# Filter layer, windowed path: message and relu tiles kept in PSUM, with the PE and Vector stages rescheduled around them

A Trainium2 kernel in raw Bass, reviewed for correctness before it was run.

## The reference

~~~python
import numpy as np
import jax
import jax.numpy as jnp
def _softmax(x, axis=-1):
    return jax.nn.softmax(x, axis=axis)
def _gelu(x):
    return jax.nn.gelu(x, approximate=True)
def _silu(x):
    return jax.nn.silu(x)
def _sigmoid(x):
    return jax.nn.sigmoid(x)
def _layernorm(x, axis=-1, eps=1e-05):
    m = jnp.mean(x, axis=axis, keepdims=True)
    v = jnp.var(x, axis=axis, keepdims=True)
    return (x - m) / jnp.sqrt(v + eps)
def _scatter_add(tgt, idx, src, axis=0):
    return tgt.at[idx].add(src)
def _segment_sum(src, seg, n):
    return jax.ops.segment_sum(src, seg, n)
kernel_name = 'mk_gnn_resnorm_d2_gnn_r8_122367'
def setup_inputs(seed: int=0):
    np.random.seed(seed)
    _w = jnp.asarray
    def _rec_inputs():
        import jax
        import jax.numpy as jnp
        _gk = jax.random.key(seed)
        x = -0.0003713 + 1 * jax.random.normal(jax.random.fold_in(_gk, 1), (12500, 128), jnp.float32)
        _s = jax.random.randint(jax.random.fold_in(_gk, 2), (200000,), 0, 12500, jnp.int32)
        _d = jax.random.randint(jax.random.fold_in(_gk, 3), (200000,), 0, 12500, jnp.int32)
        _loop = jnp.arange(12500, dtype=jnp.int32)
        src = jnp.concatenate([_s, _d, _loop])
        dst = jnp.concatenate([_d, _s, _loop])
        _o = jnp.argsort(dst, stable=True)
        src = src[_o]
        dst = dst[_o]
        edge_attr_32 = jax.random.uniform(jax.random.fold_in(_gk, 11), (412500, 32), jnp.float32, 0.0, 1)
        edge_weight = jax.random.uniform(jax.random.fold_in(_gk, 13), (412500,), jnp.float32, 0.0, 0.999999)
        return (x, src, dst, edge_attr_32, edge_weight)
    x, src, dst, edge_attr_32, edge_weight = _rec_inputs()
    def _L0_gnn_setup():
        import jax, jax.numpy as jnp
        import numpy as np
        LOG2 = float(np.log(2.0))
        def ssp(v):
            return jax.nn.softplus(v) - jnp.asarray(LOG2, v.dtype)
        key = jax.random.key(seed)
        ks = jax.random.split(key, 16)
        N, B, F, R, P = (12500, 128, 64, 32, 200000)
        inp = {'x': jax.random.normal(ks[0], (N, B), jnp.float32), 'f_ij': jax.random.uniform(ks[1], (P, R), jnp.float32), 'rcut_ij': jax.random.uniform(ks[2], (P,), jnp.float32), 'pairlist': jax.random.randint(ks[3], (2, P), 0, N, jnp.int64), 'w_in': jax.random.normal(ks[4], (B, F), jnp.float32) * (1.0 / np.sqrt(B)), 'b_in': jnp.zeros((F,), jnp.float32), 'w_f1': jax.random.normal(ks[5], (R, F), jnp.float32) * (1.0 / np.sqrt(R)), 'b_f1': jnp.zeros((F,), jnp.float32), 'w_f2': jax.random.normal(ks[6], (F, F), jnp.float32) * (1.0 / np.sqrt(F)), 'b_f2': jnp.zeros((F,), jnp.float32), 'w_o1': jax.random.normal(ks[7], (F, B), jnp.float32) * (1.0 / np.sqrt(F)), 'b_o1': jnp.zeros((B,), jnp.float32), 'w_o2': jax.random.normal(ks[8], (B, B), jnp.float32) * (1.0 / np.sqrt(B)), 'b_o2': jnp.zeros((B,), jnp.float32)}
        return inp
    _L0_gnn_all = _L0_gnn_setup()
    _L0_gnn_in = {k: v for k, v in _L0_gnn_all.items() if k in ('w_in', 'b_in', 'w_f1', 'b_f1', 'w_f2', 'b_f2', 'w_o1', 'b_o1', 'w_o2', 'b_o2')}
    del _L0_gnn_all
    def _L1_gnn_setup():
        import jax, jax.numpy as jnp
        import numpy as np
        N_NODES = 12500
        N_EDGES = 400000
        D_IN = 128
        D_OUT = 128
        BN_EPS = 1e-05
        key = jax.random.key(seed)
        k1, k2, k3, k4 = jax.random.split(key, 4)
        x = jax.random.normal(k1, (N_NODES, D_IN), dtype=jnp.float32)
        edge_index = jax.random.randint(k2, (2, N_EDGES), 0, N_NODES, dtype=jnp.int64)
        W = jax.random.normal(k3, (D_IN, D_OUT), dtype=jnp.float32) / np.sqrt(D_IN)
        b = jnp.zeros((D_OUT,), dtype=jnp.float32)
        gamma = jnp.ones((D_OUT,), dtype=jnp.float32)
        beta = jnp.zeros((D_OUT,), dtype=jnp.float32)
        return {'x': x, 'edge_index': edge_index, 'W': W, 'b': b, 'gamma': gamma, 'beta': beta}
    _L1_gnn_all = _L1_gnn_setup()
    _L1_gnn_in = {k: v for k, v in _L1_gnn_all.items() if k in ('W', 'b', 'gamma', 'beta')}
    del _L1_gnn_all
    return {'x': x, 'src': src, 'dst': dst, 'edge_attr_32': edge_attr_32, 'edge_weight': edge_weight, 'L0_gnn_w_in': _L0_gnn_in['w_in'], 'L0_gnn_b_in': _L0_gnn_in['b_in'], 'L0_gnn_w_f1': _L0_gnn_in['w_f1'], 'L0_gnn_b_f1': _L0_gnn_in['b_f1'], 'L0_gnn_w_f2': _L0_gnn_in['w_f2'], 'L0_gnn_b_f2': _L0_gnn_in['b_f2'], 'L0_gnn_w_o1': _L0_gnn_in['w_o1'], 'L0_gnn_b_o1': _L0_gnn_in['b_o1'], 'L0_gnn_w_o2': _L0_gnn_in['w_o2'], 'L0_gnn_b_o2': _L0_gnn_in['b_o2'], 'L1_gnn_W': _L1_gnn_in['W'], 'L1_gnn_b': _L1_gnn_in['b'], 'L1_gnn_gamma': _L1_gnn_in['gamma'], 'L1_gnn_beta': _L1_gnn_in['beta']}
def reference(x, src, dst, edge_attr_32, edge_weight, L0_gnn_w_in, L0_gnn_b_in, L0_gnn_w_f1, L0_gnn_b_f1, L0_gnn_w_f2, L0_gnn_b_f2, L0_gnn_w_o1, L0_gnn_b_o1, L0_gnn_w_o2, L0_gnn_b_o2, L1_gnn_W, L1_gnn_b, L1_gnn_gamma, L1_gnn_beta):
    import jax
    import jax.numpy as jnp
    def _L0_gnn_ref(x, f_ij, rcut_ij, pairlist, w_in, b_in, w_f1, b_f1, w_f2, b_f2, w_o1, b_o1, w_o2, b_o2):
        import jax, jax.numpy as jnp
        import numpy as np
        LOG2 = float(np.log(2.0))
        def ssp(v):
            return jax.nn.softplus(v) - jnp.asarray(LOG2, v.dtype)
        n_atoms = x.shape[0]
        h = x @ w_in + b_in
        Wij = ssp(f_ij @ w_f1 + b_f1) @ w_f2 + b_f2
        Wij = Wij * rcut_ij[:, None]
        idx_i, idx_j = (pairlist[0], pairlist[1])
        x_ij = h[idx_j] * Wij
        agg = jax.ops.segment_sum(x_ij, idx_i, num_segments=n_atoms)
        out = ssp(agg @ w_o1 + b_o1) @ w_o2 + b_o2
        return out
    def _L1_gnn_ref(x, edge_index, W, b, gamma, beta):
        import jax, jax.numpy as jnp
        import numpy as np
        N_NODES = 12500
        N_EDGES = 400000
        D_IN = 128
        D_OUT = 128
        BN_EPS = 1e-05
        N = x.shape[0]
        xw = x @ W
        loop = jnp.arange(N, dtype=edge_index.dtype)
        src = jnp.concatenate([edge_index[0], loop])
        dst = jnp.concatenate([edge_index[1], loop])
        deg = jax.ops.segment_sum(jnp.ones_like(dst, dtype=xw.dtype), dst, num_segments=N)
        dinv = jnp.where(deg > 0, jax.lax.rsqrt(deg), 0.0)
        norm = dinv[src] * dinv[dst]
        msg = xw[src] * norm[:, None]
        out = jax.ops.segment_sum(msg, dst, num_segments=N) + b
        mean = jnp.mean(out, axis=0)
        var = jnp.mean((out - mean) ** 2, axis=0)
        out = (out - mean) * jax.lax.rsqrt(var + BN_EPS) * gamma + beta
        return jax.nn.relu(out)
    edge_index = jnp.stack([src, dst])
    x = _layernorm(x + _L0_gnn_ref(x, edge_attr_32, edge_weight, edge_index, L0_gnn_w_in, L0_gnn_b_in, L0_gnn_w_f1, L0_gnn_b_f1, L0_gnn_w_f2, L0_gnn_b_f2, L0_gnn_w_o1, L0_gnn_b_o1, L0_gnn_w_o2, L0_gnn_b_o2), axis=-1)
    x = _layernorm(x + _L1_gnn_ref(x, edge_index, L1_gnn_W, L1_gnn_b, L1_gnn_gamma, L1_gnn_beta), axis=-1)
    return x
_drawn_inputs = setup_inputs
def setup_inputs(seed=0):
    import zlib
    import numpy as np
    out = dict(_drawn_inputs(seed))
    spreads = {'L0_gnn_b_in': (0.0, 0.1),
     'L0_gnn_b_f1': (0.0, 0.1),
     'L0_gnn_b_f2': (0.0, 0.1),
     'L0_gnn_b_o1': (0.0, 0.1),
     'L0_gnn_b_o2': (0.0, 0.1),
     'L1_gnn_b': (0.0, 0.1),
     'L1_gnn_gamma': (1.0, 0.2),
     'L1_gnn_beta': (0.0, 0.1)}
    factors = {}
    for name, (base, spread) in spreads.items():
        noise = np.random.default_rng([zlib.crc32(name.encode()), seed]).standard_normal(out[name].shape)
        drawn = base * np.exp(spread * noise) if base else spread * noise
        out[name] = jnp.asarray(drawn.astype(out[name].dtype))
    for name, factor in factors.items():
        out[name] = (out[name] * factor).astype(out[name].dtype)
    return out
~~~

## The kernel before

This version passed the check below.

Parts that the change does not touch are left out, as marked.

~~~python
from contextlib import ExitStack
import concourse.bass as bass
from concourse import mybir
F32 = mybir.dt.float32
BF16 = mybir.dt.bfloat16
I32 = mybir.dt.int32
U32 = mybir.dt.uint32
F16 = mybir.dt.float16
ALU = mybir.AluOpType
ACT = mybir.ActivationFunctionType
AX = mybir.AxisListType
P = 128
N, E = 12500, 412500
D, F, R = 128, 64, 32
J = 8
GE = J * P
G = -(-E // GE)
SEEN = G * GE - E
GC = -(-G // P)
GPAD = 416
PAD_NODE = N
TRASH = N + 1
NT = 99 * P
K = 4
NP, NC = 125, 100
B = 4
NB = NC // B
BW = B * NP
LN_EPS = BN_EPS = 1e-5
ZERO_COLS = 1056
ZEROED = 48
BIG = 33084
WORK = 11808
HI = -(-(N + 1) // P)
HALF = HI // 2
CHUNK = 512
TILES = CHUNK // P
SLOTS = 20
GB = 3
CB = GB * GE // CHUNK
NBT = 67
DENSE = NBT * GB
KP = 3
NPG = G - DENSE
KEEN = NPG - KP * NBT
FIRST = ((-10, 9), (-6, 7), (0, 7), (2, 8))
SIDE = SLOTS // 2
SHIFT = 512 - HALF
NBK = HI
BT = 36
BROWS = BT * P
FULL = 3840
HOLE = BROWS - FULL
LAST = FULL // HOLE + 1
PUT = (4 + LAST) // 2
EARLY, LATER = 6, 9
SEG = (13, 8)
SEG_AT = (0, 13 * P)
REST_AT = sum(SEG) * P
REST = BT - sum(SEG)
SEG_FROM = (201, 299)
WIDE = 112
X_USED = 5858
MROW = 3 * F + 2
HA, HB = 13, 8
HG = 32
HN = 13
HPADS = (HG * HN - G) * GE
# ... lines 69 to 104 left out
INPUTS = {"x": "x", "src": "src", "dst": "dst", "edge_attr": "edge_attr_32", "edge_weight": "edge_weight",
# ... lines 106 to 109 left out
class Memory:
    def __init__(self, nc, ctx):
        def sb(name, shape, dt=F32):
            return ctx.enter_context(nc.sbuf_tensor(name, shape, dt))
        self.h_tab = nc.dram_tensor("h_tab", [NT, F], F32)
        self.h_parts = nc.dram_tensor("h_parts", [NT, 3 * F], BF16)
        self.y_tab = nc.dram_tensor("y_tab", [NT, D], F32)
        self.y_parts = nc.dram_tensor("y_parts", [NT, 3 * D], BF16)
        self.x1_tab = nc.dram_tensor("x1_tab", [N, D], F32)
        self.agg_tab = [nc.dram_tensor(f"agg_tab{k}", [NT, F], F32) for k in range(K)]
        self.agg_sum = nc.dram_tensor("agg_sum", [NT, F], F32)
        self.agg_parts = nc.dram_tensor("agg_parts", [NBK * P, 2 * F], F32)
        self.msg_tab = nc.dram_tensor("msg_tab", [NBK * BROWS, MROW], BF16)
        self.out_tab = [nc.dram_tensor(f"out_tab{k}", [NT, D], F32) for k in range(K)]
        self.src_hl = nc.dram_tensor("src_hl", [GC * P, 2, GE], BF16)
        self.dst_hl = nc.dram_tensor("dst_hl", [GC * P, 2, GE], BF16)
        self.deg_tab = nc.dram_tensor("deg_tab", [2, NT], F32)
        self.dinv_tab = nc.dram_tensor("dinv_tab", [N], F32)
# ... lines 128 to 138 left out
        self.ps = ctx.enter_context(nc.psum_tensor("ps", [P, 8, 512], F32))
# ... lines 140 to 179 left out
        self.pick = [self.big[:, a:a + 512].bitcast(BF16) for a in (31232, 31744)]
        self.rows = self.big[:, 32256:32640]
        self.place_one = self.big[:, 32640:32768]
        self.place = self.big[:, 32768:32768 + NBT]
# ... lines 184 to 192 left out
        self.scattered = [ctx.enter_context(nc.semaphore(f"rows_scattered{s}")) for s in range(2)]
        self.agg_added = [ctx.enter_context(nc.semaphore(f"agg_added{k}")) for k in range(K)]
        self.out_added = [ctx.enter_context(nc.semaphore(f"out_added{k}")) for k in range(K)]
# ... lines 196 to 210 left out
def setup_stages(nc, m, io):
# ... lines 212 to 216 left out
    cols = {"src": m.srcF, "dst": m.dstF}
    rows = {"src": m.src_hl, "dst": m.dst_hl}
    hi_i = work[:, 0:1024].bitcast(I32)
    lo_i = work[:, 1024:2048].bitcast(I32)
# ... lines 221 to 268 left out
    with ExitStack() as ctx:
        def sem(name):
            sems.append(nc.alloc_semaphore(name="setup_" + name))
# ... lines 272 to 293 left out
        NW = 13
        hp_rows = m.h_parts[0:N, :].rearrange("(p c) d -> p (c d)", p=NP)
        @block.sync
        def _(sp):
# ... lines 298 to 310 left out
            for n in range(2 * GC):
                name, c = ("src", "dst")[n // GC], n % GC
                sp.wait_ge(s_hl, n + 1)
                sp.dma_start(rows[name][c * P:(c + 1) * P, :, :], hl[n % 2]).then_inc(s_hlst[n % 2], 16)
            sp.wait_ge(s_x, 32)
            sp.wait_ge(s_hlst[0], 16 * GC)
# ... lines 317 to 702 left out
    alone(SEG_FROM[1] + NBK - 1)
    loop(SEG_FROM[1] + NBK, n - 2)
    for g in (n - 2, n - 1, n):
        alone(g)
def filter_layer(nc, m, io):
    sems = filter_stages(nc, m, io)
    nc.clear_and_free_semaphores(sems)
    nc.all_engine_barrier()
def filter_stages(nc, m, io):
    ps, work = m.ps, m.work
    def slots(at, width, n=2):
        return [work[:, at + width * s:at + width * s + width] for s in range(n)]
    attr = slots(0, J * R)
    weight = slots(512, J)
    hwin = [v.bitcast(BF16) for v in slots(528, 3 * F // 2)]
    drow = [v[0:2, :].bitcast(BF16) for v in slots(720, GE // 2)]
    attrT = work[:, 1744:2000]
    log1p = work[:, 2000:2512]
    relu = work[:, 2512:3024]
    hid = slots(3024, 512)
    pick = [v.bitcast(BF16) for v in slots(4048, J * P // 2)]
    weighed = work[:, 5072:5584]
    hot = work[:, 5584:5584 + NBK * J // 2].bitcast(BF16).rearrange("p (h j) -> p h j", j=J)
    msg = work[:, 7664:8176]
    row = [v.bitcast(BF16).rearrange("p (j c) -> p j c", j=J) for v in slots(8176, J * MROW // 2)]
    far = work[:, 9728:10240].bitcast(BF16)
    tile_hot = m.spare[:, 0:NBK]
    prod = work[:, 10240:10240 + NBK * J].rearrange("p (h j) -> p h j", j=J)
    digit = work[:, 11024:11024 + NBK * J // 2].bitcast(BF16).rearrange("p (h j) -> p h j", j=J)
    lower = work[:, 11416:11544]
    sidx = [v.bitcast(U32) for v in slots(11544, J)]
    rank = slots(11560, J)
    count = slots(11576, 1)
    degrow = m.arena[0:1, :]
    seg = [m.xs_wide[:, SEG[0] * MROW // 2 * t:SEG[0] * MROW // 2 * (t + 1)].bitcast(BF16).rearrange("p (r c) -> p r c", c=MROW)
           for t in range(2)]
    seg_hot = m.xs_wide[:, 2522:2522 + P * SEG[0] // 2].bitcast(BF16)
    seg_low = m.xs_wide[:, 3354:3362].bitcast(BF16)
    seg_small = m.xs_wide[:, 3362:3362 + F]
    seg_agg = [m.xs_wide[:, 3426 + F * t:3426 + F * t + F] for t in range(2)]
    node_early = m.xs_wide[:, 3554:3554 + P * BT // 2].bitcast(BF16).rearrange("p (n r) -> p n r", r=BT)
    bucket = [m.arena[:, BT * MROW // 2 * t:BT * MROW // 2 * (t + 1)].bitcast(BF16).rearrange("p (r c) -> p r c", c=MROW)
# ... lines 745 to 767 left out
    summed = slots(10720, J * F)
    e_sidx = [v.bitcast(U32) for v in slots(11744, J)]
    earlier = slots(11760, J)
    first = work[:, 11776:11776 + J]
    dst_i = work[:, 2592:2592 + J].bitcast(I32)
    lo_i = work[:, 2600:2600 + J].bitcast(I32)
    hi_i = work[:, 2608:2608 + J].bitcast(I32)
    lo_f = work[:, 2616:2616 + J]
    hi_f = work[:, 2624:2624 + J]
    NHI = NT // P
    deg_hl = work[0:NHI, 8160:8160 + P]
    tabs = work[0:NP, 0:K * B * F].rearrange("p (k n) -> p k n", k=K)
    half_sum = [work[0:NP, 1024 + 256 * t:1280 + 256 * t] for t in range(3)]
    ps_deg = ps[0:1, 0, 0:P]
    ps_seg = ps[:, 0, P:P + 3 * F]
    ps_hid = ps[:, 1, :]
    ps_filt = ps[:, 2, :]
    ps_row = ps[:, 3, :]
    ps_rank = ps[:, 4, 0:NBK]
    ps_attr = ps[:, 5, 0:2 * P]
    ps_dst = ps[:, 6:8, :].rearrange("p a b -> p (a b)")
    ps_bucket = [ps[:, t, 0:3 * F] for t in range(3)]
    e_ps_attr = ps[:, 1, 0:2 * P]
    e_ps_sum = ps[:, 4, :]
    e_ps_src = ps[:, 5:7, :].rearrange("p a b -> p (a b)")
    e_ps_dst = ps[:, 7, :]
    sems = []
    with ExitStack() as ctx:
        def sem(name):
            sems.append(nc.alloc_semaphore(name="filter_" + name))
            return sems[-1]
        edges_in = [sem("edges_loaded0"), sem("edges_loaded1")]
        window_in = [sem("window_loaded0"), sem("window_loaded1")]
        gathered = [sem("rows_gathered0"), sem("rows_gathered1")]
        scattered = m.scattered
        attr_turned, attr_copied, hid_made, ln_made, hid_done = (
            sem("attr_turned"), sem("attr_copied"), sem("hid_made"), sem("ln_made"), sem("hid_done"))
        act_steps, window_turn = sem("act_steps"), sem("window_turn")
        src_out, dst_out, same_done, far_done, pick_done = (
            sem("src_broadcast"), sem("dst_broadcast"), sem("same_done"), sem("far_done"), sem("pick_done"))
        filt_made, row_picked, weighed_done, msg_done = (
            sem("filter_made"), sem("rows_picked"), sem("weighed_done"), sem("msg_done"))
        high_done, rest_done, mid_done, low_done = sem("high_done"), sem("rest_done"), sem("mid_done"), sem("low_done")
        sum_made, sum_copied, first_done, idx_done = (
            sem("sum_made"), sem("sum_copied"), sem("first_done"), sem("idx_done"))
# ... lines 813 to 838 left out
        def sync_windows(sp):
# ... lines 840 to 846 left out
            def turn(k, s):
                before = k - 1
                sp.wait_ge(dst_out, before)
                load_edges(k, s)
                sp.wait_ge(msg_done, before)
                sp.sem_inc(window_turn, 1)
                load_window(before, 1 - s)
# ... lines 854 to 910 left out
            load_edges(G - 1, 0, last=True)
            sp.wait_ge(msg_done, G - 2)
            load_window(G - 2, 1)
            sp.wait_ge(msg_done, G - 1)
            load_window(G - 1, 0, last=True)
            sp.wait_ge(deg_final, 1)
# ... lines 917 to 959 left out
        def sync_general(sp):
# ... lines 961 to 968 left out
            with sp.Fori(0, (G - 3) // 2) as i:
                for s in range(2):
                    k, before = 2 * i + s + 2, 2 * i + s + 1
                    sp.wait_ge(src_out, before)
                    load_edges(k, s)
                    sp.wait_ge(msg_done, before)
                    sp.sem_inc(window_turn, 1)
                    load_window(before, 1 - s)
            sp.wait_ge(src_out, G - 2)
            load_edges(G - 1, 0, last=True)
            sp.wait_ge(msg_done, G - 2)
            load_window(G - 2, 1)
            sp.wait_ge(msg_done, G - 1)
            load_window(G - 1, 0, last=True)
            sp.wait_ge(deg_final, 1)
# ... lines 984 to 1004 left out
            with sp.Else():
                sync_general(sp)
            sp.wait_ge(deg_stored, 32)
        def pe_windows(pe):
            def turn_attr(g, s, turn):
                pe.wait_ge(edges_in[s], 32 * (turn + 1))
                pe.wait_ge(attr_copied, free(g))
                for q in range(2):
                    t = pe.transpose(ps_attr[:, P * q:P * q + P], attr[s][:, P * q:P * q + P], m.ident[:, :])
                t.then_inc(attr_turned, 1)
            def spread_dst(g, s):
                pe.wait_ge(far_done, free(g))
                for q in range(2):
                    mm = pe.matmul(ps_dst[:, 512 * q:512 * q + 512], m.split[:, :], drow[s][:, 512 * q:512 * q + 512],
                                   start=True, stop=True)
                mm.then_inc(dst_out, 1)
            def hidden(g):
                pe.wait_ge(attr_copied, ready(g, 1))
                pe.wait_ge(ln_made, free(g))
                for q in range(4):
                    mm = pe.matmul(ps_hid[:, P * q:P * q + P], m.w1_s[:, q % 2, :], attrT[:, P * (q // 2):P * (q // 2) + P],
                                   start=True, stop=True)
                mm.then_inc(hid_made, 1)
            def rows(g, s, turn):
                pe.wait_ge(window_in[s], 32 * (turn + 1))
                pe.wait_ge(pick_done, ready(g, 0))
                pe.wait_ge(msg_done, free(g))
                for j in range(J):
                    for n in range(3):
                        mm = pe.matmul(ps_row[:, F * j:F * j + F], pick[s][:, P * j:P * j + P], hwin[s][:, F * n:F * n + F],
                                       start=(n == 0), stop=(n == 2))
                mm.then_inc(row_picked, 1)
            def filters(g, s):
                pe.wait_ge(hid_done, ready(g, 1))
                pe.wait_ge(weighed_done, free(g))
                pe.matmul(ps_filt, m.ones3[:, :], m.b2_s[:, :], start=True, stop=False, skip_group_check=True)
                for q in range(J // 2):
                    mm = pe.matmul(ps_filt[:, P * q:P * q + P], hid[s][:, P * q:P * q + P], m.w2_s[:, :],
                                   start=False, stop=(q == J // 2 - 1), skip_group_check=True)
                mm.then_inc(filt_made, 1)
            def prefix(g):
                pe.wait_ge(hots_added, ready(g, 0))
                pe.matmul(ps_rank, lower, tile_hot, start=False, stop=False, skip_group_check=True).then_inc(prefix_made, 1)
            def degrees(g, s):
                pe.wait_ge(deg_added, free(g))
                pe.matmul(ps_deg, count[s], m.ident[:, :], start=True, stop=True).then_inc(deg_turned, 1)
            def totals(g):
                pe.wait_ge(rank_mul, ready(g, 0))
                pe.matmul(ps_rank, m.below[:, :], tile_hot, start=False, stop=False, skip_group_check=True).then_inc(total_made, 1)
            def sum_seg(phase, k, s):
                q = (NBK - 1) * phase + k
                n = SEG[phase]
                pe.wait_ge(seg_hots, q + 2)
                pe.wait_ge(seg_folded, q + 1)
                hots = seg_hot[:, 0:P * n].rearrange("p (n r) -> p n r", r=n)
                for r in range(n):
                    mm = pe.matmul(ps_seg, hots[:, :, r], seg[s][:, r, 0:3 * F], start=(r == 0), stop=(r == n - 1))
                mm.then_inc(seg_summed, 1)
            def stage(before, here, after, part):
                if part and not (isinstance(part[1], int) and part[1] == 0):
                    sum_seg(part[0], part[1] - 1, slot_of(part, here) ^ 1)
                if after:
                    turn_attr(*after)
                    spread_dst(*after[:2])
                    hidden(after[0])
                if here:
                    prefix(here[0])
                    rows(*here)
                    filters(*here[:2])
                    degrees(*here[:2])
                    totals(here[0])
            pe.sem_inc(row_picked, 2)
            pe.sem_inc(filt_made, 2)
            pe.sem_inc(hid_made, 1)
            pe.sem_inc(total_made, 1)
            pe.sem_inc(deg_turned, 2)
            pe.sem_inc(bucket_summed, 3)
            pe.matmul(ps_rank, m.zeros[0:1, 0:P], m.zeros[0:1, 0:NBK], start=True, stop=False, skip_group_check=True)
            pe.wait_ge(tables_put, 4)
            pe.sem_inc(seg_summed, 1)
            staged_parts(pe, G, stage)
            def add_bucket(b, t, i):
                pe.wait_ge(nodes_hot, b + 4)
                pe.wait_ge(sums_out, b + 1)
                n = bucket_rows(b)
                hots = node_hot[t][:, 0:P * n].rearrange("p (n r) -> p n r", r=n)
# ... lines 1091 to 1094 left out
        def pe_general(pe):
            def hidden(g, s, turn):
                pe.wait_ge(edges_in[s], 32 * (turn + 1))
                pe.wait_ge(ln_made, free(g))
                for q in range(2):
                    t = pe.transpose(e_ps_attr[:, P * q:P * q + P], e_attr[s][:, P * q:P * q + P], m.ident[:, :])
                t.then_inc(attr_turned, 1)
                pe.wait_ge(attr_copied, ready(g, 1))
                for q in range(4):
                    mm = pe.matmul(ps_hid[:, P * q:P * q + P], m.w1_s[:, q % 2, :], e_attrT[:, P * (q // 2):P * (q // 2) + P],
                                   start=True, stop=True)
                mm.then_inc(hid_made, 1)
# ... lines 1107 to 1112 left out
            def filters(g, s):
                pe.wait_ge(hid_done, ready(g, 1))
                pe.wait_ge(weighed_done, free(g))
                pe.matmul(ps_filt, m.ones3[:, :], m.b2_s[:, :], start=True, stop=False, skip_group_check=True)
# ... lines 1117 to 1127 left out
            def add_rows(g, s):
                pe.wait_ge(same_done, ready(g, 1))
                pe.wait_ge(low_done, ready(g, 1))
                pe.wait_ge(sum_copied, free(g))
                for j in range(J):
# ... lines 1133 to 1155 left out
        def _(pe):
# ... lines 1157 to 1161 left out
            pe.wait_ge(attr_turned, G)
        def act_log1p(act, g, log1p, relu, steps):
            if steps == 0:
                act.wait_ge(hid_made, ready(g, 1))
                act.wait_ge(hid_done, free(g))
                nc.scalar.activation(log1p, ps_hid, ACT.Abs, bias=m.b1_s[:, 0:1]).then_inc(act_steps, 1)
            else:
                nc.scalar.activation(relu, ps_hid, ACT.Relu, bias=m.b1_s[:, 0:1])
                act.wait_ge(act_steps, 2 * g + 1)
                nc.scalar.activation(log1p, log1p, ACT.Exp, scale=-1.0).then_inc(act_steps, 1)
                act.wait_ge(act_steps, 2 * g + 2)
                nc.scalar.activation(log1p, log1p, ACT.Ln, scale=0.5, bias=m.half[:, 0:1]).then_inc(ln_made, 1)
        def act_windows(act):
            act.sem_inc(attr_copied, 1)
            act.sem_inc(ln_made, 1)
            act.sem_inc(far_done, 1)
            act.sem_inc(sums_out, 3)
# ... lines 1179 to 1186 left out
            def stage(before, here, after):
# ... lines 1188 to 1192 left out
                if before:
                    g, s, turn = before
                    act.wait_ge(msg_done, ready(g, 1))
                    act.wait_ge(scattered[s], 128 * turn + 16 * PUT)
                    nc.scalar.copy(row[s][:, :, 0:F], msg.rearrange("p (j f) -> p j f", j=J)).then_inc(high_done, 1)
                if after:
                    act_log1p(act, after[0], log1p, relu, 0)
                if before:
                    g, s, _ = before
                    act.wait_ge(rest_done, ready(g, 0))
                    nc.scalar.copy(row[s][:, :, F:2 * F], msg.rearrange("p (j f) -> p j f", j=J)).then_inc(mid_done, 1)
                if after:
                    act_log1p(act, after[0], log1p, relu, 1)
                    pick_rows(*after[:2])
            staged(act, G, stage)
# ... lines 1208 to 1217 left out
        def act_general(act):
            act.sem_inc(attr_copied, 1)
            act.sem_inc(ln_made, 1)
            act.sem_inc(sum_copied, 1)
            def stage(before, here, after):
# ... lines 1223 to 1227 left out
                if before:
                    g, s, _ = before
                    act.wait_ge(msg_done, ready(g, 1))
                    act.wait_ge(sum_made, free(g))
                    nc.scalar.copy(parts[s][:, 0:J * F], e_msg).then_inc(high_done, 1)
# ... lines 1233 to 1250 left out
        def _(act):
# ... lines 1252 to 1257 left out
            act.wait_ge(attr_copied, G)
        def dve_hidden(dve, g, hid, relu, log1p):
            dve.wait_ge(ln_made, ready(g, 1))
            dve.wait_ge(filt_made, free(g))
            nc.vector.tensor_tensor(hid, relu, log1p, ALU.add).then_inc(hid_done, 1)
        def dve_weigh(dve, g, s, weighed):
            dve.wait_ge(filt_made, ready(g, 2))
            nc.vector.tensor_tensor(weighed.rearrange("p (j f) -> p j f", j=J), ps_filt.rearrange("p (j f) -> p j f", j=J),
                                    weight[s].unsqueeze(2).to_broadcast([P, J, F]), ALU.mult).then_inc(weighed_done, 1)
            dve.wait_ge(weighed_done, ready(g, 1))
        def dve_windows(dve):
            nc.vector.tensor_copy(digit, m.iota_w[:, 0:NBK].unsqueeze(2).to_broadcast([P, NBK, J])).then_inc(tables_put, 1)
            nc.vector.tensor_scalar(lower, m.below[:, :], -1.0, 1.0, ALU.mult, ALU.add).then_inc(tables_put, 1)
            for s in range(2):
                nc.vector.memset(row[s][:, :, MROW - 1:MROW], 0.0).then_inc(tables_put, 1)
            dve.sem_inc(nodes_hot, 3)
            dve.sem_inc(deg_added, 1)
            dve.wait_ge(tables_put, 4)
            dve.wait_ge(deg_zeroed, 16)
            def message(g, s):
                dve_weigh(dve, g, s, weighed)
                dve.wait_ge(row_picked, ready(g, 2))
                dve.wait_ge(low_done, free(g))
                nc.vector.tensor_tensor(msg, ps_row, weighed, ALU.mult).then_inc(msg_done, 1)
            def rank_hots(g):
                nc.vector.tensor_tensor(hot, digit, m.hi16[:, bass.ds(g * J, J)].unsqueeze(1).to_broadcast([P, NBK, J]),
                                        ALU.is_equal).then_inc(hot_done, 1)
                dve.wait_ge(hot_done, ready(g, 0))
                dve.wait_ge(total_made, free(g))
                nc.vector.tensor_reduce(tile_hot, hot, AX.X, ALU.add).then_inc(hots_added, 1)
            def ranks(g, s):
                dve.wait_ge(prefix_made, ready(g, 0))
                nc.vector.tensor_tensor(prod, hot, ps_rank.unsqueeze(2).to_broadcast([P, NBK, J]), ALU.mult).then_inc(rank_mul, 1)
                dve.wait_ge(rank_mul, ready(g, 0))
                nc.vector.tensor_reduce(rank[s], prod.rearrange("p h j -> p j h"), AX.X, ALU.add).then_inc(rank_done, 1)
            def rest(g, s):
                dve.wait_ge(high_done, ready(g, 0))
                nc.vector.tensor_tensor(msg.rearrange("p (j f) -> p j f", j=J), msg.rearrange("p (j f) -> p j f", j=J),
                                        row[s][:, :, 0:F], ALU.subtract).then_inc(rest_done, 1)
            def low(g, s):
                nc.vector.scalar_tensor_tensor(row[s][:, :, 3 * F], m.hi16[:, bass.ds(g * J, J)], -float(P),
                                               m.srcF[:, bass.ds(g * J, J)], ALU.mult, ALU.add)
                dve.wait_ge(mid_done, ready(g, 0))
                nc.vector.tensor_tensor(row[s][:, :, 2 * F:3 * F], msg.rearrange("p (j f) -> p j f", j=J), row[s][:, :, F:2 * F],
                                        ALU.subtract).then_inc(low_done, 1)
            def places(g, s):
                dve.wait_ge(rank_done, ready(g, 0))
                nc.vector.tensor_tensor(sidx[s], rank[s], m.stat[:, bass.ds(g * J, J)], ALU.add).then_inc(idx_done, 1)
            def degrees(g):
                base = dve.value_load(m.base_i[0:1, bass.ds(g, 1)], min_val=0, max_val=N)
                dve.wait_ge(deg_turned, ready(g, 2))
                here = degrow[:, bass.ds(base, P)]
# ... lines 1310 to 1328 left out
                dve.wait_ge(seg_summed, q + 1)
                nc.vector.tensor_tensor(seg_hot[:, 0:P * n].rearrange("p (n r) -> p n r", r=n), node_early[:, :, 0:n],
                                        seg_low[:, 0:n].unsqueeze(1).to_broadcast([P, P, n]), ALU.is_equal).then_inc(seg_hots, 1)
            def seg_loads(phase, s, k):
                return 16 * (((NBK - s) // 2) * phase + 1) + 8 * (k - s)
            def part_stores(phase, s, k):
                return 16 * (((NBK - s) // 2) * phase + 1) + 8 * (k - s)
            def stage(before, here, after, part):
                if before:
                    message(*before[:2])
                if here:
                    rank_hots(here[0])
                if part and not (isinstance(part[1], int) and part[1] == 0):
                    fold_seg(part[0], part[1] - 1, slot_of(part, here) ^ 1)
                if before:
                    degrees(before[0])
                    rest(*before[:2])
                if here:
                    ranks(*here[:2])
                if before:
                    low(*before[:2])
                    places(*before[:2])
                if after:
                    dve_hidden(dve, after[0], hid[after[1]], relu, log1p)
                if part and not (isinstance(part[1], int) and part[1] == NBK - 1):
                    hot_seg(part[0], part[1], slot_of(part, here))
            for t in range(2):
                dve.sem_inc(parts_out[t], 16)
            dve.sem_inc(seg_folded, 1)
            dve.sem_inc(seg_hots, 1)
            nc.vector.tensor_copy(node_early, m.iota_w[:, :].unsqueeze(2).to_broadcast([P, P, BT])).then_inc(tables_put, 1)
            dve.wait_ge(tables_put, 5)
            staged_parts(dve, G, stage)
            dve.sem_inc(deg_final, 1)
            dve.wait_ge(total_made, free(G))
            dve.wait_ge(bucket_in[0], 16)
            nc.vector.tensor_copy(node_of, node_early).then_inc(tables_put, 1)
            dve.wait_ge(tables_put, 6)
            def hot_nodes(b, t, i):
                dve.wait_ge(bucket_in[t], 16 * i + 16)
                dve.wait_ge(nodes_hot, b + 1)
# ... lines 1370 to 1376 left out
        def dve_general(dve):
# ... lines 1378 to 1395 left out
            def indices(g, s):
                if not isinstance(g, int):
                    dve.wait_ge(msg_done, g)
                nc.vector.tensor_copy(gidx[s], m.dstF[:, bass.ds(g * J, J)]).then_inc(gidx_done, 1)
            def matches(g, s, turn, tiles):
# ... lines 1401 to 1417 left out
            def message(g, s, turn):
                dve_weigh(dve, g, s, e_weighed)
                dve.wait_ge(gathered[s], 128 * turn + 128)
                dve.wait_ge(low_done, free(g))
                nc.vector.tensor_tensor(e_msg, grow[s], e_weighed, ALU.mult).then_inc(msg_done, 1)
            def rest(g, s):
                dve.wait_ge(high_done, ready(g, 0))
                nc.vector.tensor_tensor(e_msg, e_msg, parts[s][:, 0:J * F], ALU.subtract).then_inc(rest_done, 1)
            def low(g, s):
                dve.wait_ge(mid_done, ready(g, 0))
                nc.vector.tensor_tensor(parts[s][:, 2 * J * F:], e_msg, parts[s][:, J * F:2 * J * F], ALU.subtract).then_inc(low_done, 1)
            def stage(before, here, after):
                if before:
# ... lines 1431 to 1445 left out
            dve.wait_ge(deg_counted, ready(G - 1, 1))
            dve.wait_ge(msg_done, ready(G - 1, 1))
            nc.vector.tensor_copy(deg_hl, e_ps_dst[0:NHI, 0:P]).then_inc(deg_final, 1)
        @block.vector
        def _(dve):
            dve.sem_inc(hid_done, 1)
            dve.sem_inc(weighed_done, 1)
            dve.sem_inc(msg_done, 1)
            dve.sem_inc(low_done, 1)
            flag = dve.value_load(m.flag_i[0:1, 0:1], min_val=0, max_val=1)
            with dve.If(flag == 1):
# ... lines 1457 to 1460 left out
        def pool_windows(pool):
# ... lines 1462 to 1464 left out
            def scatter(g, s, turn):
                pool.wait_ge(idx_done, ready(g, 0))
                pool.wait_ge(low_done, ready(g, 1))
                pool.sem_inc(pool_turn, 1)
                for j in range(J):
# ... lines 1470 to 1501 left out
        def pool_general(pool):
            for k in range(K):
                zero_table(pool, m.agg_tab[k], F, m.zeros, m.agg_added[k])
            def gather(g, s, turn):
                pool.wait_ge(gidx_done, ready(g, 0))
                if not isinstance(g, int):
                    pool.wait_ge(msg_done, g)
                pool.sem_inc(pool_turn, 1)
                for j in range(J):
# ... lines 1511 to 1595 left out
def node_update(nc, m, io):
# ... lines 1597 to 1599 left out
    log1p = work[:, 3072:3072 + BW]
    relu = work[:, 3584:3584 + BW]
    hid = [work[:, 4096 + 512 * s:4096 + 512 * s + BW] for s in range(2)]
    xn = [work[0:NP, 5120 + 512 * s:5632 + 512 * s] for s in range(2)]
# ... lines 1604 to 1610 left out
    y_rest = work[0:NP, 10040:10552]
    rows = m.arena[:, 0:N].rearrange("f (p c) -> f c p", c=NC)
    with ExitStack() as ctx:
        def sem(name):
            return ctx.enter_context(nc.semaphore(name))
# ... lines 1616 to 1621 left out
        agg_turned, agg_copied = sem("agg_turned"), sem("agg_copied")
        hid_made, act_steps, ln_made, hid_done = sem("hidden_made"), sem("act_order"), sem("hidden_ln"), sem("hidden_done")
        out_made, res_done = sem("out_made"), sem("residual_done")
        x_biased = sem("x_biased")
# ... lines 1626 to 1688 left out
        def _(pe):
# ... lines 1690 to 1693 left out
            def output(g, s):
                pe.wait_ge(hid_done, ready(g, 1))
                pe.wait_ge(res_done, free(g))
                for t in range(B):
# ... lines 1698 to 1721 left out
            def hidden(g):
                pe.wait_ge(agg_copied, ready(g, 1))
                pe.wait_ge(ln_made, free(g))
                pe.matmul(ps_h, m.wo1_s[:, :], aggT, start=True, stop=True).then_inc(hid_made, 1)
            def turn_y(g, s):
# ... lines 1727 to 1746 left out
        def _(act):
# ... lines 1748 to 1750 left out
            act.sem_inc(agg_copied, 1)
            act.sem_inc(ln_made, 1)
            act.sem_inc(xT_copied, 1)
            act.sem_inc(y_scaled, 1)
# ... lines 1755 to 1769 left out
            def abs_relu(g):
                act.wait_ge(hid_made, ready(g, 0))
                act.wait_ge(hid_done, free(g))
                nc.scalar.activation(log1p, ps_h, ACT.Abs, bias=m.bo1_s[:, 0:1]).then_inc(act_steps, 1)
                nc.scalar.activation(relu, ps_h, ACT.Relu, bias=m.bo1_s[:, 0:1])
            def exp_ln(g):
                act.wait_ge(act_steps, 2 * g + 1)
                nc.scalar.activation(log1p, log1p, ACT.Exp, scale=-1.0).then_inc(act_steps, 1)
                act.wait_ge(act_steps, 2 * g + 2)
                nc.scalar.activation(log1p, log1p, ACT.Ln, scale=0.5, bias=m.half[:, 0:1]).then_inc(ln_made, 1)
            def scale_y(g, s, turn):
                act.wait_ge(y_made, ready(g, 0))
# ... lines 1782 to 1817 left out
        def _(dve):
            dve.sem_inc(x1_stored[0], 16)
            dve.sem_inc(x1_stored[1], 16)
            dve.sem_inc(norm.normed, 2)
            dve.sem_inc(hid_done, 1)
            dve.sem_inc(res_done, 1)
            dve.sem_inc(yT_copied, 1)
# ... lines 1825 to 1829 left out
            def stage(at):
# ... lines 1831 to 1844 left out
                if at[1]:
                    g, s, _ = at[1]
                    dve.wait_ge(ln_made, ready(g, 1))
                    dve.wait_ge(out_made, free(g))
                    nc.vector.tensor_tensor(hid[s], relu, log1p, ALU.add).then_inc(hid_done, 1)
                if at[-1]:
                    g = at[-1][0]
                    dve.wait_ge(y_turned, ready(g, 2))
                    nc.vector.tensor_copy(rows[:, bass.ds(g * B, B), :],
                                          ps_yT.rearrange("f (t p) -> f t p", t=B)).then_inc(yT_copied, 1)
            staged_wide(dve, NB, stage)
def graph_layer(nc, m, io):
# ... lines 1857 to 1877 left out
    ps_tot = ps[:, 6, 0:BW]
    rows = m.arena[:, 0:N].rearrange("f (p c) -> f c p", c=NC)
    with ExitStack() as ctx:
        def sem(name):
            return ctx.enter_context(nc.semaphore(name))
# ... lines 1883 to 1942 left out
        def dense_products(pe):
# ... lines 1944 to 1983 left out
            def combine(b):
# ... lines 1985 to 1987 left out
                for k in range(3):
                    mm = pe.matmul(ps_comb, m.rows[:, D * k:D * k + D], m.place_one, start=(k == 0), stop=(k == 2))
                mm.then_inc(comb_made, 1)
            pe.wait_ge(sel_done, 5)
# ... lines 1992 to 2007 left out
        def dense_copies(act):
# ... lines 2009 to 2014 left out
            def unit(b, pair, c, h, first, last):
                u = 2 * b + h
                if not (last and h):
                    for i in range(CB):
                        copy(CB * (u + 1) + i, u + 1, 1 - h, i)
            def rows(b):
                act.wait_ge(applied, 2 * b + 4)
                act.wait_ge(comb_made, free(b))
                nc.scalar.copy(m.rows, ps_rows).then_inc(rows_out, 1)
            act.wait_ge(cols_put, 9)
            for i in range(CB):
                copy(i, 0, 0, i)
            batches(act, unit, rows)
        def dense_hots(dve):
            def indices(n, t):
# ... lines 2030 to 2287 left out
        def _(dve):
# ... lines 2289 to 2293 left out
            with dve.Else():
# ... lines 2295 to 2301 left out
                with dve.Fori(0, NB) as q:
                    dve.wait_ge(tabs_in, q * (16 * K) + 16 * K)
                    nc.vector.tensor_reduce(total, tabs.rearrange("p (k n) -> p n k", k=K), AX.X, ALU.add).then_inc(tot_done, 1)
                    dve.wait_ge(tot_turned, q + 1)
                    here = rows[:, bass.ds(q * B, B), :]
                    nc.vector.tensor_tensor(here, here, ps_tot.rearrange("f (t p) -> f t p", t=B), ALU.add).then_inc(tot_added, 1)
            dve.wait_ge(gidx_done, NPG)
def norm_and_store(nc, m, io):
# ... lines 2310 to 2318 left out
    ps_r = [ps[0:NP, 2 + s, :] for s in range(2)]
    rows = m.arena[:, 0:N].rearrange("f (p c) -> f c p", c=NC)
    with ExitStack() as ctx:
        def sem(name):
            return ctx.enter_context(nc.semaphore(name))
# ... lines 2324 to 2362 left out
        def _(act):
# ... lines 2364 to 2371 left out
            def stage(before, here, after):
                if after:
                    q, s, _ = after
                    act.wait_ge(turned_back, free(q))
                    nc.scalar.activation(turned[s].rearrange("f (t p) -> f t p", t=B), rows[:, bass.ds(q * B, B), :],
                                         ACT.Relu, bias=shift, scale=scale).then_inc(relu_done, 1)
                if before:
# ... lines 2379 to 2436 left out
def kernel(**inputs):
# ... lines 2438 to 2442 left out
    for name, given in INPUTS.items():
        a = np.ascontiguousarray(inputs[given])
        arrays[f"in_{name}"] = a
        io[name] = nc.dram_tensor(f"in_{name}", a.shape, mybir.dt.from_np(a.dtype), kind="ExternalInput").ap()
    io["out"] = nc.dram_tensor("out", (N, D), F32, kind="ExternalOutput").ap()
# ... lines 2448 to 2451 left out
~~~

## The change

The change drops the SBUF buffers `msg` and `relu` of the filter layer and lets both live in place in the PSUM banks that produce them, `ps_row` and `ps_hid`. Because those banks now stay occupied longer, PE waits for `low_done` before picking rows again and for `hid_done` before the next hidden product. Row picking for a group moves one stage later, next to the stage that consumes it. On the Vector engine the rank work is split into `shares` and `ranks`, so that the residual work fills the gap.

~~~diff
--- before.py
+++ after.py
@@ -717,14 +717,12 @@
     hwin = [v.bitcast(BF16) for v in slots(528, 3 * F // 2)]
     drow = [v[0:2, :].bitcast(BF16) for v in slots(720, GE // 2)]
     attrT = work[:, 1744:2000]
     log1p = work[:, 2000:2512]
-    relu = work[:, 2512:3024]
     hid = slots(3024, 512)
     pick = [v.bitcast(BF16) for v in slots(4048, J * P // 2)]
     weighed = work[:, 5072:5584]
     hot = work[:, 5584:5584 + NBK * J // 2].bitcast(BF16).rearrange("p (h j) -> p h j", j=J)
-    msg = work[:, 7664:8176]
     row = [v.bitcast(BF16).rearrange("p (j c) -> p j c", j=J) for v in slots(8176, J * MROW // 2)]
     far = work[:, 9728:10240].bitcast(BF16)
     tile_hot = m.spare[:, 0:NBK]
     prod = work[:, 10240:10240 + NBK * J].rearrange("p (h j) -> p h j", j=J)
@@ -782,8 +780,9 @@
     ps_seg = ps[:, 0, P:P + 3 * F]
     ps_hid = ps[:, 1, :]
     ps_filt = ps[:, 2, :]
     ps_row = ps[:, 3, :]
+    msg, relu = ps_row, ps_hid
     ps_rank = ps[:, 4, 0:NBK]
     ps_attr = ps[:, 5, 0:2 * P]
     ps_dst = ps[:, 6:8, :].rearrange("p a b -> p (a b)")
     ps_bucket = [ps[:, t, 0:3 * F] for t in range(3)]
@@ -1019,17 +1018,17 @@
                                    start=True, stop=True)
                 mm.then_inc(dst_out, 1)
             def hidden(g):
                 pe.wait_ge(attr_copied, ready(g, 1))
-                pe.wait_ge(ln_made, free(g))
+                pe.wait_ge(hid_done, free(g))
                 for q in range(4):
                     mm = pe.matmul(ps_hid[:, P * q:P * q + P], m.w1_s[:, q % 2, :], attrT[:, P * (q // 2):P * (q // 2) + P],
                                    start=True, stop=True)
                 mm.then_inc(hid_made, 1)
             def rows(g, s, turn):
                 pe.wait_ge(window_in[s], 32 * (turn + 1))
                 pe.wait_ge(pick_done, ready(g, 0))
-                pe.wait_ge(msg_done, free(g))
+                pe.wait_ge(low_done, free(g))
                 for j in range(J):
                     for n in range(3):
                         mm = pe.matmul(ps_row[:, F * j:F * j + F], pick[s][:, P * j:P * j + P], hwin[s][:, F * n:F * n + F],
                                        start=(n == 0), stop=(n == 2))
@@ -1060,17 +1059,19 @@
                 for r in range(n):
                     mm = pe.matmul(ps_seg, hots[:, :, r], seg[s][:, r, 0:3 * F], start=(r == 0), stop=(r == n - 1))
                 mm.then_inc(seg_summed, 1)
             def stage(before, here, after, part):
+                if after:
+                    turn_attr(*after)
+                    spread_dst(*after[:2])
+                if before:
+                    rows(*before)
                 if part and not (isinstance(part[1], int) and part[1] == 0):
                     sum_seg(part[0], part[1] - 1, slot_of(part, here) ^ 1)
                 if after:
-                    turn_attr(*after)
-                    spread_dst(*after[:2])
                     hidden(after[0])
                 if here:
                     prefix(here[0])
-                    rows(*here)
                     filters(*here[:2])
                     degrees(*here[:2])
                     totals(here[0])
             pe.sem_inc(row_picked, 2)
@@ -1276,19 +1277,19 @@
             dve.wait_ge(deg_zeroed, 16)
             def message(g, s):
                 dve_weigh(dve, g, s, weighed)
                 dve.wait_ge(row_picked, ready(g, 2))
-                dve.wait_ge(low_done, free(g))
                 nc.vector.tensor_tensor(msg, ps_row, weighed, ALU.mult).then_inc(msg_done, 1)
             def rank_hots(g):
                 nc.vector.tensor_tensor(hot, digit, m.hi16[:, bass.ds(g * J, J)].unsqueeze(1).to_broadcast([P, NBK, J]),
                                         ALU.is_equal).then_inc(hot_done, 1)
                 dve.wait_ge(hot_done, ready(g, 0))
                 dve.wait_ge(total_made, free(g))
                 nc.vector.tensor_reduce(tile_hot, hot, AX.X, ALU.add).then_inc(hots_added, 1)
-            def ranks(g, s):
+            def shares(g):
                 dve.wait_ge(prefix_made, ready(g, 0))
                 nc.vector.tensor_tensor(prod, hot, ps_rank.unsqueeze(2).to_broadcast([P, NBK, J]), ALU.mult).then_inc(rank_mul, 1)
+            def ranks(g, s):
                 dve.wait_ge(rank_mul, ready(g, 0))
                 nc.vector.tensor_reduce(rank[s], prod.rearrange("p h j -> p j h"), AX.X, ALU.add).then_inc(rank_done, 1)
             def rest(g, s):
                 dve.wait_ge(high_done, ready(g, 0))
@@ -1343,12 +1344,14 @@
                 if before:
                     degrees(before[0])
                     rest(*before[:2])
                 if here:
-                    ranks(*here[:2])
+                    shares(here[0])
                 if before:
                     low(*before[:2])
                     places(*before[:2])
+                if here:
+                    ranks(*here[:2])
                 if after:
                     dve_hidden(dve, after[0], hid[after[1]], relu, log1p)
                 if part and not (isinstance(part[1], int) and part[1] == NBK - 1):
                     hot_seg(part[0], part[1], slot_of(part, here))
~~~

## The check

The check is the build for the chip, then a run in the instruction-level simulator with its race detector on. The run must end, and the outputs must be finite and agree with the reference within bounds. The ways it can end:

A. it passes
B. a data race: two accesses to the same memory (SBUF, PSUM or DRAM) that nothing orders, a PSUM bank conflict among them
C. a semaphore race: a wait that different increments can meet, or an increment or clear that is not ordered with a wait and can change what the wait sees
D. deadlock or hang: instructions wait on each other for ever, whether the build finds the cycle, the simulator stops, or the run times out
E. NaN or inf turns up in an output or on the way
F. wrong values: finite, but they differ from the reference by more than the check allows
G. a read of memory that was never written or still holds another tile's data, or an access out of bounds
H. the build refuses the kernel: no space, an operand or instruction that the hardware rules do not allow, or a check of the builder such as low-precision accumulation
I. the chip stops the program with an error

## The review, before the run

Notation: in stage h, `before` = h-1, `here` = h, `after` = h+1. The waits imply `free(g)` = g+1 and `ready(g, n)` = g+n+1. Sorted `dst` should take the windowed path.

**Bank 3 (`ps_row`, now also `msg`).**
- PE writes it, Vector multiplies in place, ScalarE copies high, Vector subtracts in place, ScalarE copies mid, Vector subtracts into `row`.
- The chain is `row_picked`, `msg_done`, `high_done`, `rest_done`, `mid_done`, `low_done`. PE `rows` now waits `low_done, free(g)`, which with one pre-increment means `low` of g-1 is complete.
- No two engines can meet in the bank. Dropping the `low_done` wait from `message` is covered through `row_picked`.

**Bank 1 (`ps_hid`, now also `relu`).**
- `hidden(g)` waits `hid_done, free(g)`, so the Vector read of group g-1 is finished. `dve_hidden` still waits `ln_made`, issued after the Relu.
- The in-place Relu follows the Abs read on the same in-order engine with no wait between that covers the Abs. This is a write after a read, so a suspicion.
- The later `ps_bucket` use of bank 1 follows `filters(G-1)`, which waits `hid_done`.

**Operand rules.** Each changed Vector operation has one PSUM tensor input, and PSUM writes are fp32. The Trainium skill's PSUM page allows both.

**Deadlock.**
- In stage h, PE `rows(h-1)` needs `low(h-2)`, from Vector stage h-1, and a pick made in stage h-2.
- `hidden(h+1)` needs `dve_hidden(h)`, from Vector stage h-1.
- `message(h-1)` needs `rows(h-1)`, which PE issues before `prefix(h)`.
- `pick_rows(h+1)` presumably needs rows up to h-1, issued earlier in the same PE stage.
- No cycle found. Increments per group are unchanged.

**Ranks.** `places(h-1)` reads the other slot from the one `ranks(h)` writes. `totals` still waits `rank_mul`. Safe.

**`weight[s]`: least trusted.**
- `dve_weigh` reads `weight[s]` after only `dve.wait_ge(filt_made, ready(g, 2))`. No visible Vector wait names `window_in` or `edges_in`, so the DMA that fills `weight` must be ordered through PE.
- The loader bodies are not shown, but the evidence puts `weight` in `load_window`. Both `edges_in` and `window_in` count 32 per turn, two DMAs each, which fits `attr` and `drow` in one and `hwin` and `weight` in the other.
- `load_window(..., last=True)` exists even on the general path, where rows are gathered, so it carries edge data.
- `load_edges(k)` starts after `dst_out` reaches k-1. That would let it overwrite a weight that `dve_weigh(k-2)` has yet to read, while `load_window` waits for `msg_done`.

Before the change, PE stage g ran `rows(g)`, with `pe.wait_ge(window_in[s], 32 * (turn + 1))`, and then `filters(g)`. `filt_made` for g therefore implied that window g and its weights had landed.

Now `filters(g)` runs in stage g and `rows(g)` in stage g+1. For g = 0, `filters(0)` raises `filt_made` to 3 and Vector may run `dve_weigh(0)`. The first PE wait for `window_in[0] >= 32` comes in the next stage. Vector's wait on `row_picked`, which would carry that order, sits after `dve_weigh` in `message`.

Later groups repeat this: `filters(g)` follows only `rows(g-1)`, which awaited the other slot. `edges_in` cannot substitute, since `load_edges(g+1)` is issued before `load_window(g)`. The Trainium skill's DMA page says only the full completion count shows that data has landed.

In time the DMA probably lands well before the read, because the hidden path is long. Values would then be right and nothing unwritten would be read, but the DMA write and the Vector read of `weight[s]` remain unordered. A race detector should report that. The repair is a `window_in[s]` wait in `message`, or moving `dve_weigh` after the `row_picked` wait.

**Numerics.** The arithmetic stays fp32. No change expected.

Chances: A 8%, B 82%, C 2%, D 3%, E 1%, F 1%, G 2%, H 1%, I 0%.

Forecast: B.

## The result

The version failed with a data race.

~~~text
RaceCondition: Single-core race (core 0)
READ(big) without proper synchronization with prior op WRITE(big) that updates filter_window_loaded0 to 16, but this READ only waited on filter_window_loaded0 >= 0 since its last clear or decrement (64 increments before that are not counted). The prior op is SDMA packets on HWDGE queue of SP (qSPDynamicHW) engines 0,1,2,3,4,5,6,7,8,9,10,11,12,13,14,15 (#20 on engine 0).
Prior Instruction I-1259 :  SP DMACopy out=[dt.float32@big_set+16640:[[33084, 128], [1, 8]]] in=[dt.float32@in_edge_weight_set:[[8, 128], [1, 8]]] queue=qSPDynamicHW mode=Copy oob_is_err=True cce_op=AluOpType.bypass single_packet=False ant_dge_precooked=True  update:S[filter_window_loaded0]+=16
Current Instruction I-4202 : DVE TensorTensor wait:S[filter_filter_made]>=R[DVE_tmp_4199] out=[dt.float32@big_set+21200:[[33084, 128], [1, 512]]] in=[dt.float32@ps_set+1024:[[4096, 128], [1, 512]], dt.float32@big_set+16640:[[33084, 128], [1, 8], [0, 64]]] op=AluOpType.mult  update:S[filter_weighed_done]++1
~~~

## The repair

A later version passed the same check. Against the failing version:

~~~diff
--- before.py
+++ after.py
@@ -1039,18 +1039,19 @@
                 pe.matmul(ps_filt, m.ones3[:, :], m.b2_s[:, :], start=True, stop=False, skip_group_check=True)
                 for q in range(J // 2):
                     mm = pe.matmul(ps_filt[:, P * q:P * q + P], hid[s][:, P * q:P * q + P], m.w2_s[:, :],
                                    start=False, stop=(q == J // 2 - 1), skip_group_check=True)
                 mm.then_inc(filt_made, 1)
             def prefix(g):
                 pe.wait_ge(hots_added, ready(g, 0))
                 pe.matmul(ps_rank, lower, tile_hot, start=False, stop=False, skip_group_check=True).then_inc(prefix_made, 1)
             def degrees(g, s):
+                pe.wait_ge(pick_done, ready(g, 0))
                 pe.wait_ge(deg_added, free(g))
                 pe.matmul(ps_deg, count[s], m.ident[:, :], start=True, stop=True).then_inc(deg_turned, 1)
             def totals(g):
                 pe.wait_ge(rank_mul, ready(g, 0))
                 pe.matmul(ps_rank, m.below[:, :], tile_hot, start=False, stop=False, skip_group_check=True).then_inc(total_made, 1)
             def sum_seg(phase, k, s):
                 q = (NBK - 1) * phase + k
                 n = SEG[phase]
                 pe.wait_ge(seg_hots, q + 2)
@@ -1269,19 +1270,20 @@
         def dve_windows(dve):
             nc.vector.tensor_copy(digit, m.iota_w[:, 0:NBK].unsqueeze(2).to_broadcast([P, NBK, J])).then_inc(tables_put, 1)
             nc.vector.tensor_scalar(lower, m.below[:, :], -1.0, 1.0, ALU.mult, ALU.add).then_inc(tables_put, 1)
             for s in range(2):
                 nc.vector.memset(row[s][:, :, MROW - 1:MROW], 0.0).then_inc(tables_put, 1)
             dve.sem_inc(nodes_hot, 3)
             dve.sem_inc(deg_added, 1)
             dve.wait_ge(tables_put, 4)
             dve.wait_ge(deg_zeroed, 16)
-            def message(g, s):
+            def message(g, s, turn):
+                dve.wait_ge(window_in[s], 32 * (turn + 1))
                 dve_weigh(dve, g, s, weighed)
                 dve.wait_ge(row_picked, ready(g, 2))
                 nc.vector.tensor_tensor(msg, ps_row, weighed, ALU.mult).then_inc(msg_done, 1)
             def rank_hots(g):
                 nc.vector.tensor_tensor(hot, digit, m.hi16[:, bass.ds(g * J, J)].unsqueeze(1).to_broadcast([P, NBK, J]),
                                         ALU.is_equal).then_inc(hot_done, 1)
                 dve.wait_ge(hot_done, ready(g, 0))
                 dve.wait_ge(total_made, free(g))
                 nc.vector.tensor_reduce(tile_hot, hot, AX.X, ALU.add).then_inc(hots_added, 1)
@@ -1330,19 +1332,19 @@
                 dve.wait_ge(seg_summed, q + 1)
                 nc.vector.tensor_tensor(seg_hot[:, 0:P * n].rearrange("p (n r) -> p n r", r=n), node_early[:, :, 0:n],
                                         seg_low[:, 0:n].unsqueeze(1).to_broadcast([P, P, n]), ALU.is_equal).then_inc(seg_hots, 1)
             def seg_loads(phase, s, k):
                 return 16 * (((NBK - s) // 2) * phase + 1) + 8 * (k - s)
             def part_stores(phase, s, k):
                 return 16 * (((NBK - s) // 2) * phase + 1) + 8 * (k - s)
             def stage(before, here, after, part):
                 if before:
-                    message(*before[:2])
+                    message(*before)
                 if here:
                     rank_hots(here[0])
                 if part and not (isinstance(part[1], int) and part[1] == 0):
                     fold_seg(part[0], part[1] - 1, slot_of(part, here) ^ 1)
                 if before:
                     degrees(before[0])
                     rest(*before[:2])
                 if here:
                     shares(here[0])
~~~

## Which parts matter

Each of these was run through the same check:

- only the part of the repair at lines 1048 to 1048 (from `pe.wait_ge(deg_added, free(g))`) of the failing version: failed with a data race, as before
- the repair without its part at lines 1048 to 1048 (from `pe.wait_ge(deg_added, free(g))`) of the failing version: failed with a data race ("RaceCondition: Single-core race (core 0) / READ(big) without proper synchronization with prior op WRITE(big) which is Activation instruction #3867, but this READ is only synchronized with Activation instructions through #3865. / Prior Instruction I-3936 : ACT Activation wait:S[filter_far_done]>=404 out=[dt.bfloat16@big_set+40352:[[66168, 128], [1, 1024]], dt.float32@big_set+27704:[[33084, 128], [1, 1]]] in=[dt.bfloat16@big_set+51712:[[66168, 128], [1, 1024]], 1, -1, 0] func=ActivationFunctionType.Relu  update:S[filter_pick_done]++1")

## Why

Moving `rows` out of its stage on PE took away two orderings that other instructions had been borrowing from its waits.

**The race in the message.** `weighed` lies at work offset 5072 and is printed at `big_set+21200`. So `work` starts at 16128, and `big_set+16640` is work offset 512, which is `weight[0]`. The writer is the DMA from `in_edge_weight`. The reader is the multiply in `dve_weigh`, behind only `dve.wait_ge(filt_made, ready(g, 2))`.

Before the change, PE ran `rows(*here)` and then `filters(*here[:2])`. The wait `pe.wait_ge(window_in[s], 32 * (turn + 1))` in `rows` therefore stood before the increment of `filt_made`, and `dve_weigh` inherited it.

After the change, `filters(0)` runs in stage 0 and lifts `filt_made` from its preset 2 to 3, which is what group 0's message awaits. `rows(0)`, with its wait for 32, comes in stage 1. Vector waits for `row_picked` only after `dve_weigh`. So nothing connects the load to the read, and the checker finds the read ordered only with `filter_window_loaded0 >= 0`.

The write takes the semaphore to 16, its first value since the last clear or decrement, which points to the first window load of slot 0. By the code the gap recurs at later groups.

**The second race, hidden behind the first.** PE's `degrees` reads `count[s]`. The run of the repair without its part at line 1048 shows the writer: an ACT Relu that writes `pick[0]` at bf16 offset 40352 and also offset 27704, which is 16128 + 11576, `count[0]`. Before the change, `pe.wait_ge(pick_done, ready(g, 0))` in `rows` stood ahead of `degrees` in the same stage. Afterwards it came one stage late.

That Relu waits for `far_done` 404. G is 403, and `ready(402, 1)` is 404, so it belongs to the last group.

A likely reason is that in every earlier stage `hidden(after[0])` precedes `degrees` on PE and waits for the next group's `attr_copied`. ACT appears to issue that copy after the current group's pick. The last stage has no `after`, and the nearest ACT order left is `hid_done` through the Ln. If the far step and the pick follow that Ln, they are instructions 3866 and 3867, and the order ends at 3865 as printed. The ACT lines for the copy and the pick are not printed, so this part is inference.

**The repair.** `dve.wait_ge(window_in[s], 32 * (turn + 1))` in `message` makes Vector wait until both window DMAs of that turn have finished. `pe.wait_ge(pick_done, ready(g, 0))` in `degrees` restores the order from the pick instruction, which also writes `count[s]`, to the matmul that reads it. Both are real completion waits before the read, so they cure the faults. The `turn` parameter and `message(*before)` only carry the count.

The partial runs decide that both are needed. The `pick_done` line alone still failed with a data race as before. The `window_in` part alone failed with the `count` race.

**Not settled.** The second report does not print its reading instruction. `degrees` is inferred from the address and from where the curing line stands. The source of the "64 increments" before that clear or decrement is not shown. Whether either read actually saw stale bytes is not shown. The in-place use of `ps_row` and `ps_hid`, the `shares` split and the changed PSUM waits stay in the version that passed, so they are not the cause.

## On a chip

It could do harm: the Trainium skill's DMA page says only the full completion count shows that a transfer has landed, so a late load would let Vector multiply by stale weights with no error. If the second report is read rightly above, the last group's degree matmul could likewise read an old `count[0]`. Both loads or writes may well arrive in time, and no run on a chip is shown.

## The review in hindsight

The forecast was right and named the race the tool reported. The deciding step compared PE's old and new order and saw that `filt_made` no longer implied the `window_in[s]` wait, while Vector's own `row_picked` wait comes after `dve_weigh`.

There is one real flaw. Of the waits that left the stage with `rows`, the review traced what other instructions had relied on for `window_in[s]`. It did not ask what relied on `pe.wait_ge(pick_done, ready(g, 0))`. In `degrees`, the matmul on `count[s]` was visible with only `pe.wait_ge(deg_added, free(g))` before it, and `degrees` had stayed behind in the earlier stage. The writer of `count` stands in lines left out, but the unguarded read could have been listed as an open question beside `weight[s]`.

So "The repair is a `window_in[s]` wait in `message`" was incomplete: the run with that part alone failed on `count`. The alternative, moving `dve_weigh` after the `row_picked` wait, was not run and adds no order for `count` either.

## What to carry to other kernels

When a block that contains waits moves to another stage, list every wait in it. For each one, find the later instructions on that engine, and on engines signalled by it, that relied on the wait without naming it. Give each consumer its own wait on the producer of the data it reads. Check the first and last stages separately, and rerun after each fix, because one reported race can hide another.
